# A change to a kernel

A Trainium2 kernel in raw Bass. Each change is traced through the code before it is run; then its result is given, and at the end why.

## The inputs

From the reference program:

~~~python
kernel_name = 'mk_adaln_d2_jaxref_r8_d8c63c'
~~~

The reference program's inputs, by name, type and shape:

~~~text
L0_attn_x: float32 [16, 256, 128]
L0_attn_Wattn: float32 [128, 384]
L0_attn_battn: float32 [384]
L0_attn_Wproj: float32 [128, 128]
L0_attn_bproj: float32 [128]
L0_attn_embk: float32 [128, 8]
L0_attn_embv: float32 [128, 8]
L0_ffn_gate_w: float32 [128, 8]
L0_ffn_c_fc: float32 [8, 128, 512]
L0_ffn_fc_bias: float32 [8, 1, 512]
L0_ffn_c_proj: float32 [8, 512, 128]
L0_ffn_proj_bias: float32 [8, 1, 128]
L0_c: float32 [16, 128]
L0_wmod: float32 [128, 768]
L1_attn_wq: float32 [128, 128]
L1_attn_bq: float32 [128]
L1_attn_wk: float32 [128, 128]
L1_attn_bk: float32 [128]
L1_attn_wv: float32 [128, 128]
L1_attn_bv: float32 [128]
L1_attn_wo: float32 [128, 128]
L1_attn_bo: float32 [128]
L1_attn_wi1: float32 [64, 128]
L1_attn_bi1: float32 [64]
L1_attn_wi2: float32 [1, 64]
L1_attn_bi2: float32 [1]
L1_ffn_Wr: float32 [128, 8]
L1_ffn_br: float32 [8]
L1_ffn_Wi: float32 [8, 128, 512]
L1_ffn_bi: float32 [8, 512]
L1_ffn_Wg: float32 [8, 128, 512]
L1_ffn_bg: float32 [8, 512]
L1_ffn_Wo: float32 [8, 512, 128]
L1_ffn_bo: float32 [8, 128]
L1_ffn_gamma: float32 [8, 128]
L1_ffn_beta: float32 [8, 128]
L1_c: float32 [16, 128]
L1_wmod: float32 [128, 768]
~~~

## The kernel

This version passes the check below. Parts that the changes do not touch are left out, as marked.

~~~python
from contextlib import ExitStack
import concourse.bass as bass
from concourse import mybir
ALU = mybir.AluOpType
ACT = mybir.ActivationFunctionType
AX = mybir.AxisListType
F32 = mybir.dt.float32
# ... lines 8 to 13 stand in the diff
NTOK = B * T
NT = NTOK // P
CH = 512
NCH = NTOK // CH
NREL = 128
LN_EPS = 1e-5
NEG = -2.0 ** 100
QK_SCALE = HD ** -0.5
GATE_FLOOR = 0.25
TB = 8
TILES = T // TB
HALVES = 2 * B
E = 8
def view(ap, offset, dims):
    return bass.AP(ap.tensor, ap.offset + offset, [list(ap.ap[0])] + dims)
def wait(eng, sem, value):
    if isinstance(value, int) and value <= 0:
        return
    eng.wait_ge(sem, value)
def phase_semaphore(nc, k, name):
    sem = nc.alloc_semaphore(name)
    k.semaphores.append(sem)
    return sem
# ... lines 37 to 43 left out
        self.eng, self.sem, self.n = eng, sem, 0
# ... lines 45 to 48 left out
def norm_phase(nc, k, name, layer, beside, r, counted):
    with ExitStack() as ctx:
        def sb(n, s, dt=F32):
            return ctx.enter_context(nc.sbuf_tensor(n + name, s, dt))
        def sem(n):
            return phase_semaphore(nc, k, n + name)
# ... lines 55 to 58 left out
        ps_out = ctx.enter_context(nc.psum_tensor("ps_out" + name, [P, 2, CH], F32))
        ps_rows = ctx.enter_context(nc.psum_tensor("ps_rows" + name, [P, 3, CH], F32))
# ... lines 61 to 149 left out
        def _(act):
# ... lines 151 to 154 left out
            def normalise(c):
                act.wait_ge(shift_ready, c // 2 + 1)
                wait(act, back, c - 2)
                for j in range(4):
                    t = 4 * c + j
                    m = act.activation(normed[:, c % 3, j * P:(j + 1) * P], k.x[:, t, :], ACT.Identity,
                                       scale=rstd[:, t:t + 1], bias=shift[:, t:t + 1])
                m.then_inc(norm_act, 1)
            def modulate(c):
                act.wait_ge(back, c + 1)
                for s in range(CH // T):
                    b = c * (CH // T) + s
                    m = act.activation(k.hT[:, b * T:(b + 1) * T], ps_out[:, c % 2, s * T:(s + 1) * T], ACT.Identity,
                                       scale=k.mod[:, layer, 3, b:b + 1], bias=k.mod[:, layer, 2, b:b + 1])
                m.then_inc(h_ready, 1)
            def copy_rows(c):
                act.wait_ge(rows_turned, 2 * c + 1)
                act.activation(r.rows[:, 4 * c:4 * c + 2, :], ps_rows[:, 2 * c % 3, 0:2 * (C + E)].rearrange("p (j c) -> p j c", j=2),
                               ACT.Copy).then_inc(r.rows_act, 1)
# ... lines 174 to 211 left out
def open_phase(nc, d, k, a):
    with ExitStack() as ctx:
        def sb(n, s, dt=F32):
            return ctx.enter_context(nc.sbuf_tensor(n, s, dt))
        def sem(n):
            return phase_semaphore(nc, k, n)
# ... lines 218 to 233 left out
        ps_g = ctx.enter_context(nc.psum_tensor("ps_g0", [P, 2, CH], F32))
        ps_h = ctx.enter_context(nc.psum_tensor("ps_h0", [P, 2, CH], F32))
        ps_q = ctx.enter_context(nc.psum_tensor("ps_q0", [P, CH], F32))
        ps_k = ctx.enter_context(nc.psum_tensor("ps_k0", [P, CH], F32))
        ps_v = ctx.enter_context(nc.psum_tensor("ps_v0", [P, CH], F32))
        ps_m = ctx.enter_context(nc.psum_tensor("ps_m0", [P, CH], F32))
# ... lines 240 to 306 left out
        def _(pool):
            step = Chain(pool, pool_step)
            step(pool.memset(k.ident[:, :], 0.0))
            pool.affine_select(out=k.ident[:, :], in_=k.ident[:, :], compare_op=ALU.not_equal, fill=1.0, base=0,
                               pattern=[[-1, P]], channel_multiplier=1).then_inc(ident_ready, 1)
# ... lines 312 to 315 left out
            pool.affine_select(out=flip[:, :], in_=flip[:, :], compare_op=ALU.not_equal, fill=1.0, base=1 - P,
                               pattern=[[1, P]], channel_multiplier=1).then_inc(flip_ready, 1)
            step(pool.iota(a.row_no[:, :], [[0, 1]], base=0, channel_multiplier=1))
            step(pool.iota(a.key_no[:, :, :], [[-BLOCK, 2], [1, PAIR]], base=0, channel_multiplier=0, allow_small_or_imprecise_dtypes=True))
            pool.sem_inc(iota_ready, 1)
            def band(out, pattern, width):
                step(pool.affine_select(out=out, in_=out, compare_op=ALU.is_ge, fill=0.0, base=0,
                                        pattern=pattern, channel_multiplier=1))
                step(pool.affine_select(out=out, in_=out, compare_op=ALU.is_ge, fill=0.0, base=width - 1,
                                        pattern=[[-s, n] for s, n in pattern], channel_multiplier=-1))
# ... lines 326 to 333 left out
            for p in range(4):
                q = view(a.head_rows[QUADRANT * p:QUADRANT * (p + 1), 0, :], 0, [[HD, 4], [1, HD]])
                step(pool.affine_select(out=q, in_=q, compare_op=ALU.is_ge, fill=0.0, base=0,
                                        pattern=[[-TB, 4], [0, HD]], channel_multiplier=1))
                step(pool.affine_select(out=q, in_=q, compare_op=ALU.is_ge, fill=0.0, base=TB - 1,
                                        pattern=[[TB, 4], [0, HD]], channel_multiplier=-1))
            step(pool.memset(a.own_query[:, :, :], 0.0))
            for p in range(4):
                for h in range(4):
                    q = a.own_query[QUADRANT * p:QUADRANT * (p + 1), p, :]
                    step(pool.affine_select(out=q, in_=q, compare_op=ALU.not_equal, fill=1.0, base=-TB * h,
                                            pattern=[[-1, TB]], channel_multiplier=1))
            step(pool.memset(a.query_ones[:, :, :, :], 0.0))
            for p in range(4):
                q = a.query_ones[QUADRANT * p:QUADRANT * (p + 1), :, :, :]
                step(pool.affine_select(out=q, in_=q, compare_op=ALU.not_equal, fill=1.0, base=0,
                                        pattern=[[-TB, 4], [0, 4], [-1, TB]], channel_multiplier=1))
# ... lines 351 to 353 left out
            step(pool.affine_select(out=own, in_=own, compare_op=ALU.is_ge, fill=0.0, base=-3 * HD,
                                    pattern=[[-4 * HD, 4], [HD, 4]], channel_multiplier=1))
            step(pool.affine_select(out=own, in_=own, compare_op=ALU.is_ge, fill=0.0, base=4 * HD - 1,
                                    pattern=[[4 * HD, 4], [-HD, 4]], channel_multiplier=-1))
            step(pool.memset(a.fold[:, :, :], 0.0))
            m = view(a.fold[:, 0, :], 0, [[5 * HD, 4], [1, HD]])
            for r in range(P // HD):
                step(pool.affine_select(out=m, in_=m, compare_op=ALU.not_equal, fill=1.0, base=-HD * r,
                                        pattern=[[0, 4], [-1, HD]], channel_multiplier=1))
# ... lines 363 to 377 left out
        def _(pe):
# ... lines 379 to 401 left out
            def modulation(l):
                pe.wait_ge(cond_copied, l + 1)
                pe.wait_ge(wmod_in[l], 16)
                for i, j in enumerate((0, 1, 3, 4)):
                    pe.matmul(ps_m[:, (4 * l + i + 2) * B:(4 * l + i + 3) * B], wmod[:, l, j * C:(j + 1) * C],
                              cond_T[:, l, :], start=True, stop=True, skip_group_check=True)
                pe.matmul(ps_g[0:B, l, 0:2 * C], cond_T[:, l, :], view(wmod[:, l, 2 * C:], 0, [[3 * C, 2], [1, C]]),
                          start=True, stop=True, skip_group_check=True).then_inc(mod_ready, 1)
# ... lines 410 to 428 left out
        def _(act):
            def modulate(n):
# ... lines 431 to 433 left out
                for s in range(CH // T):
                    b = n * (CH // T) + s
                    m = act.activation(k.hT[:, b * T:(b + 1) * T], ps_h[:, n % 2, s * T:(s + 1) * T], ACT.Identity,
                                       scale=k.mod[:, 0, 1, b:b + 1], bias=k.mod[:, 0, 0, b:b + 1])
# ... lines 438 to 442 left out
            def normalise(n):
                act.wait_ge(shift_ready, n + 1)
                wait(act, back, n - 1)
                for j in range(4):
                    t = 4 * n + j
                    m = act.activation(normed[:, n % 2, j * P:(j + 1) * P], x_rows[:, t, :], ACT.Identity,
                                       scale=rstd[:, t:t + 1], bias=shift[:, t:t + 1])
# ... lines 450 to 454 left out
            act.activation(cond_exp[:, :, :], cond[:, :, :], ACT.Exp, scale=-1.0).then_inc(exp_ready, 1)
# ... lines 456 to 465 left out
            act.activation(flip_v[:, :], ps_v[:, P:P + HD], ACT.Copy).then_inc(flip_copied, 1)
# ... lines 467 to 477 left out
        def _(dve):
# ... lines 479 to 517 left out
            step(dve.tensor_scalar(a.future[:, :, :], a.key_no[:, :, :], a.row_t[:, 0:1], NEG, ALU.is_gt, ALU.mult))
# ... lines 519 to 555 left out
def rel_attention_phase(nc, k, a):
    with ExitStack() as ctx:
        def sb(n, s, dt=F32):
            return ctx.enter_context(nc.sbuf_tensor(n, s, dt))
        def sem(n):
            return phase_semaphore(nc, k, n)
# ... lines 562 to 573 left out
        ps_s = ctx.enter_context(nc.psum_tensor("ps_s", [P, GROUPS, CH], F32))
        ps_t = ctx.enter_context(nc.psum_tensor("ps_t", [P, 2, CH], F32))
        ps_r = ctx.enter_context(nc.psum_tensor("ps_r", [P, CH], F32))
        ps_y = ctx.enter_context(nc.psum_tensor("ps_y", [P, 2, T], F32))
# ... lines 578 to 681 left out
        def _(pe):
            def scores(m):
# ... lines 684 to 689 left out
                for s in range(2):
                    for p in range(GROUPS):
                        seen = n - BLOCK * (1 - s)
                        pe.matmul(ps_s[:, p, s * n:s * n + seen], a.q_diag[rows(p), b % 2, 2 * j + s, :],
                                  a.kT[rows(p), b * T:b * T + seen], start=s == 0, stop=False, skip_group_check=True)
                for p in range(GROUPS):
                    pe.matmul(view(ps_s[:, p, :], n - PAIR, [[n, 2], [1, PAIR]]), a.query_rows[rows(p), :], a.future[rows(p), :, :],
                              start=False, stop=False, skip_group_check=True)
                for s in range(2):
                    for hp in range(2):
                        for i in range(4):
                            for z in range(2):
# ... lines 702 to 704 left out
                                x = pe.matmul(ps_s[rows(i), 2 * z + hp, s * n + near.start:s * n + near.stop],
                                              a.q_rel[64 * z:64 * (z + 1), b % 2, tile, hp, :],
                                              a.e_rel[64 * z:64 * (z + 1), at + near.start:at + near.stop], start=False, stop=True,
                                              skip_group_check=True)
# ... lines 709 to 720 left out
            def rel_values(m):
# ... lines 722 to 724 left out
                for w in range(4):
                    for ch in range(len(chunks(m))):
                        for g in range(4):
                            u = 2 * (w % 2) + g // 2
                            t0 = PAIR * j + 16 * w + 4 * g - P * ch
                            x = pe.matmul(ps_r[rows(g), 64 * w:64 * (w + 1)], a.ev[:, HD * (T - 4 - t0):HD * (T - t0)],
                                          view(probT[:, store(m, ch), 0, (2 * j + w // 2) % 4, :], u * QUADRANT + 4 * (g % 2),
                                               [[4 * P, 4], [TB, 4], [1, 4]]),
                                          start=w == 0 and ch == 0, stop=ch == len(chunks(m)) - 1, skip_group_check=True)
                x.then_inc(rel_done, 1)
            def values(b, half):
# ... lines 736 to 739 left out
                for h in range(4):
                    for ch in range(half + 1):
                        for p in range(GROUPS):
                            pe.matmul(ps_y[rows(p), 0, P * half:P * (half + 1)], v_diag[:, b % 2, ch, 4 * p + h, :],
                                      view(probT[:, half + ch, p, 0, :], TB * h, [[QUADRANT, 16], [1, TB]]),
                                      start=half == 0 and h == 0, stop=False, skip_group_check=True)
            def denominators(b):
                pe.wait_ge(inv_spread, b + 1)
                for p in range(GROUPS):
                    x = pe.matmul(ps_y[rows(p), 1, :], a.head_rows[:, :, :], inv_diag[:, p, :, :],
                                  start=False, stop=True, skip_group_check=True)
                x.then_inc(inv_turned, 1)
            def fold(b, half):
                u = 2 * b + half
                pe.wait_ge(rel_masked, 2 * (u + 1))
                for h in range(4):
                    for p in range(GROUPS):
                        x = pe.matmul(ps_y[rows(p), 0, P * half:P * (half + 1)], a.fold[:, h, :],
                                      rel_y[:, u % 3, :, 4 * p + h, :], start=False, stop=True, skip_group_check=True)
                x.then_inc(folded, 1)
            def project(b):
                pe.wait_ge(y_ready, b + 1)
                pe.wait_ge(wproj_ready, b + 1)
                for u in range(2):
                    x = pe.matmul(ps_y[:, 0, u * P:(u + 1) * P], y_T[:, b % 2, u * P:(u + 1) * P], wproj[:, b % 2, :],
                                  start=True, stop=True, skip_group_check=True)
# ... lines 766 to 809 left out
        def _(dve):
            def shift(m):
                n = keys(m)
                dve.wait_ge(score, m + 1)
                dve.tensor_reduce(neg_max[:, m % 2, :, :], split(ps_s[:, 0, :], m), AX.X, ALU.max, negate=True).then_inc(maxed, 1)
# ... lines 815 to 818 left out
            def row_sums(m):
                b, j = place(m)
                dve.wait_ge(expd, m + 1)
                dve.tensor_reduce(row_sum[:, b % 2, :, 2 * j:2 * j + 2], split(prob[:, m % 2, 0, :], m), AX.X, ALU.add).then_inc(summed, 1)
# ... lines 823 to 865 left out
        def _(act):
# ... lines 867 to 870 left out
            def copy(m):
                j, t = m % NP, turns(m)
                for unit in units(m):
                    act.wait_ge(turned, t + 1)
                    for row, to, n, ch, s in unit:
                        act.activation(probT[to:to + n, store(m, ch), :, (2 * j + s) % 4, :],
                                       ps_t[row:row + n, t % 2, :].rearrange("p (g c) -> p g c", g=GROUPS),
                                       ACT.Copy).then_inc(copied, 1)
                    t += 1
            def copy_rel(m):
                act.wait_ge(rel_done, m + 1)
                wait(act, rel_masked, m - 2)
                act.activation(rel_raw[:, m % 3, :], ps_r[:, 0:T], ACT.Copy).then_inc(rel_copied, 1)
# ... lines 884 to 898 left out
def sparse_loads(sp, d, a):
    def column(name, n):
# ... lines 901 to 904 left out
    sp.dma_start(a.bq[:, :], column("L1_attn_bq", P), allow_slow_non_contiguous=True).then_inc(a.w_in, 16)
    sp.dma_start(a.bi1[:, :], column("L1_attn_bi1", C // 2), allow_slow_non_contiguous=True).then_inc(a.w_in, 16)
# ... lines 907 to 914 left out
def middle_phase(nc, k, r, a):
    with ExitStack() as ctx:
        def sb(n, s, dt=F32):
            return ctx.enter_context(nc.sbuf_tensor(n, s, dt))
        def sem(n):
            return phase_semaphore(nc, k, n)
# ... lines 921 to 923 left out
        before = sb("before", [P, 2, T])
# ... lines 925 to 936 left out
        ps_out = ctx.enter_context(nc.psum_tensor("ps_out1", [P, CH], F32))
        ps_q = ctx.enter_context(nc.psum_tensor("ps_q1", [P, CH], F32))
        ps_kv = ctx.enter_context(nc.psum_tensor("ps_kv1", [P, 2, CH], F32))
        ps_i = ctx.enter_context(nc.psum_tensor("ps_i1", [P, CH], F32))
        ps_col = ctx.enter_context(nc.psum_tensor("ps_col1", [P, CH], F32))
        part = ctx.enter_context(nc.psum_tensor("ps_part1", [P, 2, 4, C], F32))
# ... lines 943 to 960 left out
        def _(pool):
# ... lines 962 to 970 left out
            step(pool.affine_select(out=before[:, :, :], in_=before[:, :, :], compare_op=ALU.is_gt, fill=0.0, base=0,
                                    pattern=[[P, 2], [-1, T]], channel_multiplier=1))
            step(pool.memset(a.head_mask[:, :], 1.0))
            for p in range(4):
                m = a.head_mask[4 * HD * p:4 * HD * (p + 1), :]
                step(pool.affine_select(out=m, in_=m, compare_op=ALU.is_ge, fill=0.0, base=0,
                                        pattern=[[-HD, 4]], channel_multiplier=1))
                step(pool.affine_select(out=m, in_=m, compare_op=ALU.is_ge, fill=0.0, base=HD - 1,
                                        pattern=[[HD, 4]], channel_multiplier=-1))
            pool.iota(a.places[:, :], [[1, KEPT]], base=0, channel_multiplier=0,
# ... lines 981 to 1034 left out
        def _(act):
            def weigh(n):
                act.wait_ge(rows_in[n], 16 * TOPK)
                wait(act, both_ready, 4 * (n - 1))
                for j in range(4):
                    t = 4 * n + j
                    act.activation(part[:, n % 2, j, :], got[:, 0, t, :], ACT.Copy, scale=r.weight[:, t:t + 1]).then_inc(part_ready, 1)
# ... lines 1042 to 1045 left out
            def normalize(n):
                act.wait_ge(shift_ready, n + 1)
                wait(act, back, n - 1)
                for j in range(4):
                    t = 4 * n + j
                    m = act.activation(normed[:, n % 2, j * P:(j + 1) * P], k.x[:, t, :], ACT.Identity,
                                       scale=rstd[:, t:t + 1], bias=shift[:, t:t + 1])
                m.then_inc(norm_done, 1)
            def modulate(n):
                act.wait_ge(back, n + 1)
                wait(act, kv_ready, 2 * (n - 1))
                for s in range(CH // T):
                    b = n * (CH // T) + s
                    m = act.activation(hT[:, n % 2, s * T:(s + 1) * T], ps_out[:, s * T:(s + 1) * T], ACT.Identity,
                                       scale=k.mod[:, 1, 1, b:b + 1], bias=k.mod[:, 1, 0, b:b + 1])
# ... lines 1061 to 1065 left out
            def queries(n):
                act.wait_ge(q_ready, n + 1)
                act.activation(a.qT[:, n * CH:(n + 1) * CH], ps_q[:, :], ACT.Identity, scale=QK_SCALE,
# ... lines 1069 to 1074 left out
            act.activation(w_T[:, :], ps_q[:, 0:3 * C], ACT.Copy).then_inc(w_copied, 1)
            act.activation(a.wo_T[:, :], ps_q[:, 3 * C:4 * C], ACT.Copy).then_inc(w_copied, 1)
            act.activation(wi1_T[:, :], ps_kv[:, 0, 0:C // 2], ACT.Copy).then_inc(w_copied, 1)
# ... lines 1078 to 1097 left out
        def _(dve):
# ... lines 1099 to 1132 left out
            def rank(n):
# ... lines 1134 to 1140 left out
                for j in range(4):
                    t = 4 * n + j
                    m = dve.scalar_tensor_tensor(out=compared[:, j, :], in0=imp_row[:, t // 2 * T:(t // 2 + 1) * T],
                                                 scalar=imp_col[:, t:t + 1], in1=before[:, t % 2, :],
                                                 op0=ALU.subtract, op1=ALU.is_gt, accum_out=a.rank[:, t:t + 1])
# ... lines 1146 to 1177 left out
def sparse_attention_phase(nc, k, a):
    with ExitStack() as ctx:
        def sb(n, s, dt=F32):
            return ctx.enter_context(nc.sbuf_tensor(n, s, dt))
        def sem(n):
            return phase_semaphore(nc, k, n)
# ... lines 1184 to 1196 left out
        ps_s = ctx.enter_context(nc.psum_tensor("ps_s1", [P, 4, CH], F32))
        ps_t = ctx.enter_context(nc.psum_tensor("ps_t1", [P, 2, CH], F32))
        ps_y = ctx.enter_context(nc.psum_tensor("ps_y1", [P, 2, T], F32))
        ps_g = ctx.enter_context(nc.psum_tensor("ps_g1", [P, CH], F32))
# ... lines 1201 to 1229 left out
        def _(pe):
# ... lines 1231 to 1259 left out
            def values(b, parts):
# ... lines 1261 to 1263 left out
                for c in parts:
                    for p in range(4):
                        pe.matmul(ps_y[group(p), 0, :], v_flat[:, b % 3, c, p, :], probT[:, b % 2, c, p, :],
                                  start=c == 0, stop=c == CHUNKS - 1, skip_group_check=True)
# ... lines 1268 to 1272 left out
            def project(b):
# ... lines 1274 to 1277 left out
                for u in range(2):
                    x = pe.matmul(ps_g[:, out_at + u * P:out_at + (u + 1) * P], y_T[:, b % 2, u * P:(u + 1) * P], wo[:, b % 2, :],
                                  start=True, stop=True, skip_group_check=True)
# ... lines 1281 to 1302 left out
        def _(dve):
            def shift(m):
                s = view(ps_s[:, 0, :], 0, [[CH, 4], [KEPT, 4], [1, KEPT]])
                dve.wait_ge(score, m + 1)
                dve.tensor_reduce(neg_max[:, m % 2, :, :], s, AX.X, ALU.max, negate=True).then_inc(maxed, 1)
# ... lines 1308 to 1312 left out
            def row_sums(m):
                dve.wait_ge(quarter_done, m + 1)
                dve.tensor_reduce(row_sum[:, m // 2 % 2, m % 2, :], quartered[:, m % 2, :, :], AX.X, ALU.add).then_inc(summed, 1)
# ... lines 1316 to 1339 left out
        def _(act):
            def split_values(b):
# ... lines 1342 to 1344 left out
                act.activation(k_rows[:, b % 2, :], ps_g[:, k_at:k_at + KEPT], ACT.Copy).then_inc(k_copied, 1)
                if b >= 2:
                    act.wait_ge(v_in[b % 2], 16 * len(pieces) * (b // 2))
                act.activation(v_rows[:, b % 2, :], ps_g[0:KEPT, v_at:v_at + C], ACT.Copy).then_inc(v_ready, 1)
# ... lines 1349 to 1352 left out
            def copy(m, parts):
                b, u = m // 2, m % 2
                for c in parts:
                    t, n = CHUNKS * m + c, flat_rows(c)
                    act.wait_ge(turned, t + 1)
                    act.activation(probT[0:n, b % 2, c, :, u * P:(u + 1) * P],
                                   ps_t[0:n, t % 2, :].rearrange("p (g q) -> p g q", g=4), ACT.Copy).then_inc(copied, 1)
            def copy_inv(b):
                act.wait_ge(y_done, b + 1)
                act.activation(inv_y[:, :], ps_y[:, 1, :], ACT.Copy).then_inc(inv_copied, 1)
# ... lines 1363 to 1378 left out
        def _(pool):
            def choose(b):
                wait(pool, gathered, b - 1)
                for ch in range(2):
                    m = pool.tensor_scalar(select[:, b % 2, ch, :], a.places[:, :], a.rank[:, 2 * b + ch:2 * b + ch + 1], None,
                                           ALU.is_equal)
# ... lines 1385 to 1429 left out
TOPK = 2
# ... lines 1431 to 1435 left out
SC = NTOK * TOPK // P + E - 1
PAIR_TILES = (SC - E) // 2
XTILES = PAIR_TILES + SC - 2 * PAIR_TILES
# ... lines 1439 to 1442 left out
KT = TOPK * NT
GROUP = 8
BATCHES = KT // GROUP
ROWS = 8
def route_tables(nc, k, r, name, gate_w, gate_b, weights):
# ... lines 1448 to 1451 left out
    def beside(block):
# ... lines 1453 to 1458 left out
                for g in range(FK):
                    sp.dma_start(r.fc_biases[:, :, f, g], b[:, g * P:(g + 1) * P].rearrange("e p -> p e"),
                                 allow_slow_non_contiguous=True).then_inc(r.tables_in, 16)
            for i, t in enumerate(weights.rows):
                sp.dma_start(r.out_rows[:, i, :, :], bass.AP(t.tensor, 0, [[0, P], [1, E * C]])).then_inc(r.tables_in, 16)
            for n in range(NCH):
                sp.wait_ge(r.rows_act, n + 1)
                sp.wait_ge(r.rows_dve, n + 1)
                sp.dma_start(k.h_dram[1:NTOK + 1, :].rearrange("(n p) c -> p n c", p=P)[:, 4 * n:4 * n + 4, :],
                             r.rows[:, 4 * n:4 * n + 4, 0:C]).then_inc(r.h_stored, 16)
                if n == 0:
                    sp.dma_start(k.h_dram[0:1, :], r.rows[0:1, 0, 0:C]).then_inc(r.h_stored, 16)
        @block.gpsimd
        def _(pool):
            step = Chain(pool, pool_step)
            def count(out, pattern, base=0, channel_multiplier=0):
                step(pool.iota(out, pattern, base=base, channel_multiplier=channel_multiplier,
                               allow_small_or_imprecise_dtypes=True))
            step(pool.memset(r.later[:, :], 0.0))
            step(pool.affine_select(out=r.later[:, :], in_=r.later[:, :], compare_op=ALU.is_gt, fill=-1.0, base=0,
                                    pattern=[[1, P]], channel_multiplier=-1))
            count(r.prio[:, :], [[-1, E]], base=E)
# ... lines 1481 to 1488 stand in the diff
            pool.sem_inc(r.const_ready, 1)
    return beside
def gather_rows(pool, k, r, j):
    slot = j % ROWS
    for h in range(halves(j)):
        c = first_half(j) + h
        pool.indirect_dma_start(out=r.x_rows[:, slot, h, :], out_offset=None, in_=k.h_dram,
                                in_offset=bass.IndirectOffsetOnAxis(ap=r.token[:, c:c + 1], axis=0)).then_inc(r.x_in[slot], 16)
def route_phase(nc, k, r, name, biased, capacity, weights):
    with ExitStack() as ctx:
        def sb(n, s, dt=F32):
            return ctx.enter_context(nc.sbuf_tensor(n + name, s, dt))
        def sem(n):
            return phase_semaphore(nc, k, n + name)
        logit = r.rows[:, :, C:C + E]
        hit = sb("hit", [P, TOPK, NT, E])
        eq = sb("eq", [P, NT, E])
        top = sb("top", [P, TOPK, NT])
        best = sb("best", [P, NT])
        gap, warm = sb("gap", [P, NT]), sb("warm_r", [P, 1])
        upto = sb("upto", [P, KT, E])
        rank = sb("rank_e", [P, KT, E])
        ranked = sb("ranked_e", [P, KT, E])
        keep = sb("keep", [P, KT])
        need = sb("need", [P, E])
        pairs_i, odd_i = sb("pairs_i", [P, E], I32), sb("odd_i", [P, E], I32)
        pairs, odd = sb("pairs", [P, E]), sb("odd", [P, E])
        past, past_odd = sb("past", [P, E]), sb("past_odd", [P, E])
        bound, top_half = sb("bound", [P, E]), sb("top_half", [P, 1])
        start, last = sb("start", [P, E]), sb("last", [P, E])
        late = sb("late", [P, KT, E])
        past_all = sb("past_all", [P, XTILES])
        more = sb("more", [P, E, MAXH])
# ... lines 1522 to 1541 stand in the diff
            if r.resident:
                for e in range(E):
                    for f, (w, _) in enumerate(weights.fc):
                        sp.dma_start(r.fc[:, e, f, :], w[e, :, :]).then_inc(r.weights_in, 16)
                    sp.dma_start(r.proj[:, e, :, :], weights.proj[e, :, :].rearrange("(f p) c -> p f c", p=P)).then_inc(r.weights_in, 16)
            sp.wait_ge(r.h_stored, 16 * (NCH + 1))
        @block.gpsimd
        def _(pool):
            pool.wait_ge(r.h_stored, 16 * (NCH + 1))
            pool.wait_ge(r.token_ready, 1)
            gather_rows(pool, k, r, 0)
        @block.tensor
        def _(pe):
            pe.wait_ge(r.const_ready, 1)
            pe.wait_ge(hit_ready, 1)
            h = hit[:, :, :, :].rearrange("p c t e -> p (c t e)")
            pe.matmul(ps[:, 0, :], later[:, :], h, start=True, stop=False)
            pe.wait_ge(upto_ready, 1)
            pe.matmul(ps[:, 1, 0:E], k.ones[:, :], upto[:, KT - 1, :], start=True, stop=True).then_inc(total_ready, 1)
# ... lines 1561 to 1572 stand in the diff
            act.wait_ge(gap_ready, 1)
            act.activation(gap[:, :], gap[:, :], ACT.Exp).then_inc(exp_ready, 1)
# ... lines 1575 to 1583 stand in the diff
            step = Chain(dve, dve_step)
            def over_e(v, n=NT):
                return view(v, 0, [[1, n], [0, E]])
            def for_all(v, n=NT):
                return view(v, 0, [[0, n], [1, E]])
            dve.wait_ge(r.rows_act, NCH)
            dve.wait_ge(r.const_ready, 1)
            dve.wait_ge(r.w_in, r.loads)
            if biased:
                step(dve.tensor_tensor(logit[:, :, :], logit[:, :, :], for_all(bias[:, :]), ALU.add))
            for c in range(TOPK):
                step(dve.tensor_reduce(top[:, c, :], logit[:, :, :], AX.X, ALU.max))
                step(dve.tensor_tensor(eq[:, :, :], logit[:, :, :], over_e(top[:, c, :]), ALU.is_equal))
                step(dve.tensor_tensor(eq[:, :, :], eq[:, :, :], for_all(prio[:, :]), ALU.mult))
                step(dve.tensor_reduce(best[:, :], eq[:, :, :], AX.X, ALU.max))
                step(dve.tensor_tensor(hit[:, c, :, :], eq[:, :, :], over_e(best[:, :]), ALU.is_equal))
                if c == 0:
                    step(dve.scalar_tensor_tensor(out=logit[:, :, :], in0=hit[:, 0, :, :], scalar=NEG, in1=logit[:, :, :],
                                                  op0=ALU.mult, op1=ALU.add))
            dve.tensor_tensor(gap[:, :], top[:, 1, :], top[:, 0, :], ALU.subtract).then_inc(gap_ready, 1)
            dve.sem_inc(hit_ready, 1)
            hits = hit[:, :, :, :].rearrange("p c t e -> p (c t) e")
            for e in range(E):
                m = dve.tensor_tensor_scan(view(upto[:, :, :], e, [[E, KT]]), k.ones[:, 0:KT],
                                           view(hits, e, [[E, KT]]), 0.0, ALU.mult, ALU.add)
            m.then_inc(upto_ready, 1)
            place = ps[:, 0, :].rearrange("p (n e) -> p n e", e=E)
# ... lines 1611 to 1613 left out
            step(dve.tensor_tensor(r.weight[:, NT:KT], r.weight[:, 0:NT], gap[:, :], ALU.mult))
            dve.wait_ge(total_ready, 1)
            step(dve.tensor_tensor(more[:, :, :], view(ps[:, 1, 0:E], 0, [[1, E], [0, MAXH]]), steps[:, :, :], ALU.is_gt))
            step(dve.tensor_reduce(need[:, :], more[:, :, :], AX.X, ALU.add))
            step(dve.tensor_copy(pairs_i[:, :], need[:, :]))
            step(dve.tensor_scalar(odd_i[:, :], pairs_i[:, :], 1, None, ALU.bitwise_and))
            step(dve.tensor_copy(odd[:, :], odd_i[:, :]))
            step(dve.tensor_tensor(pairs[:, :], need[:, :], odd[:, :], ALU.subtract))
            step(dve.tensor_tensor_scan(past[:, :], k.ones[:, 0:E], pairs[:, :], 0.0, ALU.mult, ALU.add))
            step(dve.tensor_tensor_scan(past_odd[:, :], k.ones[:, 0:E], odd[:, :], 0.0, ALU.mult, ALU.add))
            step(dve.tensor_scalar(top_half[:, :], past[:, E - 1:E], float(2 * PAIR_TILES), None, ALU.max))
            step(dve.tensor_scalar(past_odd[:, :], past_odd[:, :], top_half[:, 0:1], None, ALU.add))
            step(dve.tensor_scalar(bound[:, :], pairs[:, :], float(P), None, ALU.mult))
            step(dve.tensor_tensor(start[:, :], past[:, :], pairs[:, :], ALU.subtract))
            step(dve.tensor_scalar(start[:, :], start[:, :], float(P), None, ALU.mult))
            step(dve.tensor_tensor(last[:, :], past_odd[:, :], odd[:, :], ALU.subtract))
            step(dve.tensor_tensor(last[:, :], last[:, :], past[:, :], ALU.subtract))
            step(dve.tensor_scalar(last[:, :], last[:, :], float(P), None, ALU.mult))
            dve.wait_ge(rank_ready, 1)
            if capacity is not None:
                step(dve.tensor_tensor(ranked[:, :, :], place, hits, ALU.mult))
                step(dve.tensor_reduce(keep[:, :], ranked[:, :, :], AX.X, ALU.add))
            step(dve.tensor_tensor(late[:, :, :], place, for_all(bound[:, :], KT), ALU.is_ge))
            step(dve.tensor_tensor(late[:, :, :], late[:, :, :], for_all(last[:, :], KT), ALU.mult))
            step(dve.tensor_tensor(rank[:, :, :], place, for_all(start[:, :], KT), ALU.add))
            step(dve.tensor_tensor(rank[:, :, :], rank[:, :, :], late[:, :, :], ALU.add))
            step(dve.tensor_tensor(ranked[:, :, :], rank[:, :, :], hits, ALU.mult))
            step(dve.tensor_reduce(slot[:, :], ranked[:, :, :], AX.X, ALU.add))
# ... lines 1642 to 1658 stand in the diff
            step(dve.tensor_tensor(reached, at, for_all(past[:, :], XTILES), ALU.is_ge))
            step(dve.tensor_tensor(at, at, for_all(past_odd[:, :], XTILES), ALU.is_ge))
            step(dve.tensor_tensor(at, at, reached, ALU.add))
            step(dve.tensor_reduce(tile_e[:, :], at, AX.X, ALU.add))
            step(dve.tensor_tensor(tile_e[:, :], tile_e[:, :], past_all[:, :], ALU.add))
            step(dve.tensor_scalar(r.expert[:, :], tile_e[:, :], float(E - 1), None, ALU.min))
            if capacity is not None:
# ... lines 1666 to 1673 stand in the diff
                                          op0=ALU.is_equal, op1=ALU.mult))
            step(dve.scalar_tensor_tensor(out=r.dest[:, :], in0=owner[:, :], scalar=-1.0, in1=free[:, :],
                                          op0=ALU.add, op1=ALU.add))
UNROLL = 4
LEAD = 2
def choice_rows(sp, k, r, n):
    for c in range(TOPK):
        first = c * NT + 4 * n
        sp.dma_start(r.got[:, c, 4 * n:4 * n + 4, :],
                     k.y_dram.rearrange("(n p) c -> p n c", p=P)[:, first:first + 4, :]).then_inc(r.rows_in[n], 16)
def expert_phase(nc, k, r, name, weights, gated, ahead):
    nf = len(weights.fc)
    nr = len(weights.rows)
    nw = nf + 2
    resident = r.resident
    with ExitStack() as ctx:
        def sb(n, s, dt=F32):
            return ctx.enter_context(nc.sbuf_tensor(n + name, s, dt))
        def sem(n):
            return phase_semaphore(nc, k, n + name)
        fc = sb("fc", [P, UNROLL, nf, FF])
        proj = sb("proj", [P, UNROLL, FK, C])
# ... lines 1696 to 1702 left out
        ps_x = ctx.enter_context(nc.psum_tensor("ps_x" + name, [P, CH], F32))
        ps_h = ctx.enter_context(nc.psum_tensor("ps_h" + name, [P, nf, 2, 2, XS], F32))
        ps_o = ctx.enter_context(nc.psum_tensor("ps_o" + name, [P, 2, CH], F32))
# ... lines 1706 to 1722 left out
        def count(j):
            return j // UNROLL + 1
# ... lines 1725 to 1748 left out
        def _(pe):
            def first_layer(n):
# ... lines 1751 to 1753 left out
                else:
                    pe.wait_ge(w_in[slot], 16 * nw * count(n))
# ... lines 1756 to 1787 left out
        def _(act):
            def copy_weights(n):
# ... lines 1790 to 1793 left out
                act.activation(fc[:, s, :, :].rearrange("p l f -> p (l f)"), r.fc[:, bass.ds(e, 1), :, :].rearrange("p o l f -> p (o l f)"), ACT.Copy)
                act.activation(fc_bias[:, s, :], fc_biases[:, bass.ds(e, 1), :, :].rearrange("p o l f -> p (o l f)"), ACT.Copy)
                act.activation(proj[:, s, :, :].rearrange("p f c -> p (f c)"), r.proj[:, bass.ds(e, 1), :, :].rearrange("p o f c -> p (o f c)"),
                               ACT.Copy).then_inc(w_copied, 1)
# ... lines 1798 to 1804 left out
            for n in range(-1, XTILES + 1):
                if exists(n):
# ... lines 1807 to 1809 left out
                    for g in range(2):
                        for l in range(nf):
# ... lines 1812 to 1814 left out
                            for f in (2 * g, 2 * g + 1):
                                m = act.activation(out[:, slot % 2, f, 0:w], ps_h[:, l, g, f % 2, 0:w],
                                                   ACT.Tanh if l else ACT.Gelu, scale=0.5 if l else 1.0,
# ... lines 1818 to 1820 left out
                if exists(n):
                    act.wait_ge(x_turned, n + 1)
                    wait(act, fc_ready, 2 * nf * (n - 1))
                    act.activation(x_T[:, n % 2, 0:P * halves(n)], ps_x[:, 0:P * halves(n)], ACT.Copy).then_inc(x_copied, 1)
# ... lines 1825 to 1932 left out
def final_phase(nc, d, k, r):
    with ExitStack() as ctx:
        def sb(n, s, dt=F32):
            return ctx.enter_context(nc.sbuf_tensor(n, s, dt))
        def sem(n):
            return phase_semaphore(nc, k, n)
        got, rows_in = r.got, r.rows_in
        part = ctx.enter_context(nc.psum_tensor("ps_part_f", [P, 3, 4, C], F32))
# ... lines 1941 to 1947 left out
        def _(act):
            for n in range(NCH):
                act.wait_ge(rows_in[n], 16 * TOPK)
                wait(act, both_ready, 4 * (n - 2))
                for j in range(4):
                    t = 4 * n + j
                    act.activation(part[:, n % 3, j, :], got[:, 0, t, :], ACT.Copy, scale=r.weight[:, t:t + 1]).then_inc(part_ready, 1)
# ... lines 1955 to 1983 left out
            out = d["out"].rearrange("(n p) c -> p n c", p=P)
            for n in range(NCH):
                sp.wait_ge(added, n + 1)
                sp.dma_start(out[:, 4 * n:4 * n + 4, :], k.x[:, 4 * n:4 * n + 4, :]).then_inc(stored, 16)
            sp.wait_ge(stored, 16 * NCH)
def experts(nc, d, k, name, layer, gate_w, gate_b, capacity, weights, gated, ahead, then):
    with ExitStack() as ctx:
        def sb(n, s, dt=F32):
            return ctx.enter_context(nc.sbuf_tensor(n + name, s, dt))
        r = Place()
        r.weight, r.expert = sb("weight", [P, KT]), sb("expert", [P, XTILES], I32)
        r.token, r.dest = sb("token", [P, SC], I32), sb("dest", [P, SC], I32)
        r.x_rows = sb("x_rows", [P, ROWS, 2, C])
        r.x_in = [phase_semaphore(nc, k, f"x_in{i}_" + name) for i in range(ROWS)]
        r.token_ready = phase_semaphore(nc, k, "token_ready" + name)
        r.resident = True
        if r.resident:
            r.fc, r.proj = sb("fc_all", [P, E, len(weights.fc), FF]), sb("proj_all", [P, E, FK, C])
        r.fc_biases, r.out_rows = sb("fc_biases", [P, E, len(weights.fc), FK]), sb("out_rows", [P, len(weights.rows), E, C])
        with ExitStack() as early:
            def tb(n, s, dt=F32):
                return early.enter_context(nc.sbuf_tensor(n + name, s, dt))
# ... lines 2006 to 2013 stand in the diff
            route_phase(nc, k, r, name, gate_b is not None, capacity, weights)
        r.got = sb("got", [P, TOPK, NT, C])
        r.gates, r.gates_in, r.gates_at = sb("gates", [P, B, C]), phase_semaphore(nc, k, "gates_in_" + name), (3 * layer + 2) * C
        r.rows_in = [phase_semaphore(nc, k, f"rows_in{n}_" + name) for n in range(NCH)]
        expert_phase(nc, k, r, "_x" + name, weights, gated, ahead)
        then(r)
def layer0_experts(nc, d, k, ahead, then):
    w = Place()
    w.fc = [(d["L0_ffn_c_fc"], d["L0_ffn_fc_bias"].rearrange("e o f -> (e o) f"))]
    w.proj = d["L0_ffn_c_proj"]
    w.rows = [d["L0_ffn_proj_bias"]]
    experts(nc, d, k, "_m0", 0, d["L0_ffn_gate_w"], None, CAPACITY, w, False, ahead, then)
def layers_between(nc, d, k):
    with ExitStack() as ctx:
        def sb(n, s, dt=F32):
            return ctx.enter_context(nc.sbuf_tensor(n, s, dt))
        a = Place()
        a.qT, a.kv = sb("qT1", [P, NTOK]), sb("kv1", [P, NT, 2 * C])
        a.wo_T = sb("wo_T", [P, C])
        a.rank, a.places = sb("rank", [P, NT]), sb("places", [P, KEPT])
        a.head_mask = sb("head_mask1", [P, 4])
        with ExitStack() as early:
            def tb(n, s):
                return early.enter_context(nc.sbuf_tensor(n, s, F32))
            a.w_rows = tb("w_rows1", [P, 4, C])
            a.wi1_rows, a.wi2, a.bi2 = tb("wi1_rows", [C // 2, C]), tb("wi2", [C // 2, 1]), tb("bi2", [P, 1])
            a.bq, a.bi1, a.bkv = tb("bq1", [P, 1]), tb("bi1", [C // 2, 1]), tb("bkv1", [P, 2 * C])
# ... lines 2041 to 2059 left out
def build(nc, d):
    with ExitStack() as ctx:
        def sb(n, s, dt=F32):
            return ctx.enter_context(nc.sbuf_tensor(n, s, dt))
# ... lines 2064 to 2071 left out
        k.y_dram = nc.dram_tensor("y_dram", (TOPK * NTOK + SC * P, C), F32, kind="Internal").ap()
# ... lines 2073 to 2075 left out
def layer0_attention(nc, d, k):
    with ExitStack() as ctx:
        def sb(n, s, dt=F32):
            return ctx.enter_context(nc.sbuf_tensor(n, s, dt))
# ... lines 2080 to 2098 left out
        with ExitStack() as early:
            def tb(n, s):
                return early.enter_context(nc.sbuf_tensor(n, s, F32))
            k.hT = tb("hT0", [P, NTOK])
            a.wqkv, a.bqk, a.bv, a.far = tb("wqkv0", [P, 3 * C]), tb("bqk0", [P, 2]), tb("bv0", [P, C]), tb("far", [P, 3])
            a.line_k = tb("line_k", [HD, LINE_W])
# ... lines 2105 to 2127 left out
~~~

## The check

Each version is built for the chip and then run in the instruction-level simulator with its race detector on. The run must end, and the outputs must be finite and agree with the reference within bounds. A version can fail by a data race, a semaphore race, a deadlock, NaN or inf, wrong values, a read of memory that it has not written, or a refusal by the build. The simulator fills memory that was never written with NaN and refuses most reads of bytes that still belong to an earlier tile.

## Change 1, to the kernel above

~~~diff
--- before.py
+++ after.py
@@ -8,6 +8,7 @@
 I32 = mybir.dt.int32
 U32 = mybir.dt.uint32
 BF16 = mybir.dt.bfloat16
+F16 = mybir.dt.float16
 P = 128
 B, T, C, H = 16, 256, 128, 16
 HD = C // H
@@ -1481,8 +1482,8 @@
             count(r.steps[:, :, :], [[0, E], [P, MAXH]])
             count(r.lane[:, :, :], [[1, P], [0, GROUP]])
             count(r.column[:, :, :], [[1, SC], [0, GROUP]])
-            count(r.tile_id[:, :], [[P, KT]])
-            count(r.lane_id[:, :], [[0, 1]], base=1, channel_multiplier=1)
+            count(r.low_id[:, :], [[P, BATCHES]], base=1, channel_multiplier=1)
+            count(r.high_id[:, :], [[BATCHES * P, GROUP]])
             count(r.slot_id[:, :], [[P, SC]], base=TOPK * NTOK + 1, channel_multiplier=1)
             count(r.tile_no[:, 0:PAIR_TILES, :], [[2, PAIR_TILES], [0, E]])
             count(r.tile_no[:, PAIR_TILES:XTILES, :], [[1, XTILES - PAIR_TILES], [0, E]], base=2 * PAIR_TILES)
@@ -1522,20 +1523,21 @@
         slot = sb("slot_f", [P, KT])
         tile_e = sb("tile_e", [P, XTILES])
         slot_i, part_i = sb("slot_i", [P, KT], I32), sb("part_i", [P, 2, KT], I32)
-        part_f = sb("part_f", [P, 2, KT], BF16)
-        lane_hit = sb("lane_hit", [P, 2, P, GROUP], BF16)
-        column_eq = sb("column_eq", [P, 2, SC, GROUP], BF16)
-        column_id = sb("column_id", [P, 2, 2, SC, GROUP], BF16)
+        part_f = sb("part_f", [P, 2, BATCHES, GROUP], F16)
+        lane_hit = sb("lane_hit", [P, 2, P, GROUP], F16)
+        column_eq = sb("column_eq", [P, 2, SC, GROUP], F16)
+        column_id = sb("column_id", [P, 2, GROUP, SC], F16)
+        high = sb("high", [P, GROUP, SC])
         owner = sb("owner", [P, SC])
         second, free = sb("second", [P, SC]), sb("free", [P, SC])
-        ps = ctx.enter_context(nc.psum_tensor("ps_route" + name, [P, 3, CH], F32))
+        ps = ctx.enter_context(nc.psum_tensor("ps_route" + name, [P, 4, CH], F32))
         bias, prio, later, steps, tile_no = r.bias, r.prio, r.later, r.steps, r.tile_no
-        lane, column, tile_id, lane_id, slot_id = r.lane, r.column, r.tile_id, r.lane_id, r.slot_id
+        lane, column, low_id, high_id, slot_id = r.lane, r.column, r.low_id, r.high_id, r.slot_id
         dve_step = sem("dve_step")
         gap_ready, exp_ready, hit_ready, upto_ready = sem("gap_ready"), sem("exp_ready"), sem("hit_ready"), sem("upto_ready")
         total_ready, rank_ready = sem("total_ready"), sem("rank_ready")
         lane_ready, eq_ready, placed = sem("lane_ready"), sem("eq_ready"), sem("placed")
-        lane_id_ready, tile_id_ready = sem("lane_id_ready"), sem("tile_id_ready")
+        id_ready = sem("id_ready")
         block = ctx.enter_context(nc.Block())
         @block.sync
         def _(sp):
@@ -1561,12 +1563,10 @@
             pe.matmul(ps[:, 0, :], k.ones[:, :], upto[:, :, :].rearrange("p n e -> p (n e)"), start=False, stop=True).then_inc(rank_ready, 1)
             for g in range(BATCHES):
                 pe.wait_ge(lane_ready, g + 1)
-                pe.wait_ge(lane_id_ready, g + 1)
-                pe.wait_ge(tile_id_ready, g + 1)
+                pe.wait_ge(id_ready, g + 1)
                 for i in range(GROUP):
-                    n = GROUP * g + i
-                    m = pe.matmul(ps[:, 2, 0:2 * SC], lane_hit[:, g % 2, :, i],
-                                  view(column_id[:, g % 2, :, :, :], i, [[GROUP, 2 * SC]]), start=n == 0, stop=n == KT - 1)
+                    m = pe.matmul(ps[:, 2 + i // 4, i % 4 * SC:(i % 4 + 1) * SC], lane_hit[:, g % 2, :, i], column_id[:, g % 2, i, :],
+                                  start=g == 0, stop=g == BATCHES - 1, skip_group_check=True)
                 m.then_inc(placed, 1)
         @block.scalar
         def _(act):
@@ -1575,9 +1575,8 @@
             for g in range(BATCHES):
                 act.wait_ge(eq_ready, g + 1)
                 wait(act, placed, g - 1)
-                act.activation(column_id[:, g % 2, 0, :, :].rearrange("p s i -> p (s i)"),
-                               column_eq[:, g % 2, :, :].rearrange("p s i -> p (s i)"), ACT.Copy,
-                               scale=lane_id[:, 0:1]).then_inc(lane_id_ready, 1)
+                act.activation(view(column_id[:, g % 2, :, :], 0, [[1, SC], [SC, GROUP]]), column_eq[:, g % 2, :, :], ACT.Copy,
+                               scale=low_id[:, g:g + 1]).then_inc(id_ready, 1)
             act.activation(warm[:, :], k.eps[:, 0:1], ACT.Gelu)
         @block.vector
         def _(dve):
@@ -1642,17 +1641,16 @@
             step(dve.tensor_copy(slot_i[:, :], slot[:, :]))
             step(dve.tensor_scalar(part_i[:, 0, :], slot_i[:, :], P.bit_length() - 1, None, ALU.logical_shift_right))
             step(dve.tensor_scalar(part_i[:, 1, :], slot_i[:, :], P - 1, None, ALU.bitwise_and))
-            step(dve.tensor_copy(part_f[:, :, :], part_i[:, :, :]))
+            for q in range(2):
+                m = dve.tensor_copy(part_f[:, q, :, :], view(part_i[:, q, :], 0, [[1, BATCHES], [BATCHES, GROUP]]))
+            step(m)
             for g in range(BATCHES):
-                wait(dve, lane_id_ready, g - 1)
+                wait(dve, id_ready, g - 1)
                 dve.tensor_tensor(column_eq[:, g % 2, :, :], column[:, :, :],
-                                  view(part_f[:, 0, :], GROUP * g, [[0, SC], [1, GROUP]]), ALU.is_equal).then_inc(eq_ready, 1)
+                                  view(part_f[:, 0, g, :], 0, [[0, SC], [1, GROUP]]), ALU.is_equal).then_inc(eq_ready, 1)
                 wait(dve, placed, g - 1)
                 dve.tensor_tensor(lane_hit[:, g % 2, :, :], lane[:, :, :],
-                                  view(part_f[:, 1, :], GROUP * g, [[0, P], [1, GROUP]]), ALU.is_equal).then_inc(lane_ready, 1)
-                dve.wait_ge(eq_ready, g + 1)
-                dve.tensor_tensor(column_id[:, g % 2, 1, :, :], column_eq[:, g % 2, :, :],
-                                  view(tile_id[:, :], GROUP * g, [[0, SC], [1, GROUP]]), ALU.mult).then_inc(tile_id_ready, 1)
+                                  view(part_f[:, 1, g, :], 0, [[0, P], [1, GROUP]]), ALU.is_equal).then_inc(lane_ready, 1)
             at = tile_no[:, :, :]
             reached = view(late[:, 0, :], 0, [[E, XTILES], [1, E]])
             step(dve.tensor_scalar(past_all[:, :], view(at, 0, [[E, XTILES]]), top_half[:, 0:1], -float(E), ALU.is_ge, ALU.mult))
@@ -1666,8 +1664,12 @@
                 step(dve.scalar_tensor_tensor(out=r.weight[:, :], in0=keep[:, :], scalar=float(capacity), in1=r.weight[:, :],
                                               op0=ALU.is_lt, op1=ALU.mult))
             dve.wait_ge(placed, BATCHES)
-            step(dve.tensor_copy(owner[:, :], ps[:, 2, 0:SC]))
-            step(dve.tensor_tensor(owner[:, :], owner[:, :], ps[:, 2, SC:2 * SC], ALU.add))
+            lows = view(ps[:, 2, :], 0, [[CH, 2], [SC, 4], [1, SC]])
+            highs = view(high[:, :, :], 0, [[4 * SC, 2], [SC, 4], [1, SC]])
+            step(dve.scalar_tensor_tensor(out=highs, in0=lows, scalar=0.0, in1=view(high_id[:, :], 0, [[4, 2], [1, 4], [0, SC]]),
+                                          op0=ALU.is_gt, op1=ALU.mult))
+            step(dve.tensor_tensor(highs, highs, lows, ALU.add))
+            step(dve.tensor_reduce(owner[:, :], view(high[:, :, :], 0, [[1, SC], [SC, GROUP]]), AX.X, ALU.add))
             step(dve.tensor_scalar(second[:, :], owner[:, :], float(NTOK), float(-NTOK), ALU.is_gt, ALU.mult))
             dve.tensor_tensor(r.token[:, :], owner[:, :], second[:, :], ALU.add).then_inc(r.token_ready, 1)
             step(dve.scalar_tensor_tensor(out=free[:, :], in0=owner[:, :], scalar=0.0, in1=slot_id[:, :],
@@ -2006,8 +2008,8 @@
             k.hT = tb("hT", [P, NTOK])
             r.w, r.bias, r.prio, r.later = tb("gate_w", [P, E]), tb("gate_b", [P, E]), tb("prio", [P, E]), tb("earlier", [P, P])
             r.steps, r.tile_no = tb("steps", [P, E, MAXH]), tb("tile_no", [P, XTILES, E])
-            r.lane, r.column = tb("lane", [P, P, GROUP], BF16), tb("column", [P, SC, GROUP], BF16)
-            r.tile_id, r.lane_id = tb("tile_id", [P, KT], BF16), tb("lane_id", [P, 1])
+            r.lane, r.column = tb("lane", [P, P, GROUP], F16), tb("column", [P, SC, GROUP], F16)
+            r.low_id, r.high_id = tb("low_id", [P, BATCHES]), tb("high_id", [P, GROUP])
             r.slot_id = tb("slot_id", [P, SC])
             r.rows = tb("h_rows", [P, NT, C + E])
             norm_phase(nc, k, "_n" + name, layer, route_tables(nc, k, r, name, gate_w, gate_b, weights), r, layer == 0)
~~~

### Trace

1. The diff, hunk by hunk.
 - F16 is added as a dtype name.
 - The iotas for tile_id and lane_id become `low_id` [P, BATCHES] and `high_id` [P, GROUP].
 - part_f, lane_hit, column_eq and column_id become F16. column_id turns into [P, 2, GROUP, SC], `high` is added, and ps_route grows from 3 banks to 4. One semaphore, id_ready, replaces two.
 - PE: eight separate outputs of SC columns in banks 2 and 3, with `start=g == 0`.
 - ACT: one scaled copy writes column_id.
 - DVE: part_f is reordered, and the tile_id multiply and its eq_ready wait go.
 - DVE: owner is now built from lows, highs and a reduction.
 - The tables are allocated under the new names.

2. Constants. NTOK = 4096, NT = 32, KT = 64, GROUP = 8, BATCHES = 8. SC = 64 + 7 = 71, XTILES = 40.

3. Ids. `view(part_i[:, q, :], 0, [[1, BATCHES], [BATCHES, GROUP]])` places tile n = g + 8i at (g, i). low_id[p, g] = 128g + p + 1 runs from 1 to 1024, and high_id[i] = 1024i. The sum is 128(g + 8i) + p + 1, which is the old id. Every integer to 1024 is exact in fp16, as are slot columns up to 70 and lanes up to 127. The arithmetic agrees.

4. New names. low_id and high_id are written by pool `count` before `pool.sem_inc(r.const_ready, 1)`. DVE waits `dve.wait_ge(r.const_ready, 1)` before its first use. ACT reads low_id only after eq_ready, which DVE raises after that wait, so the write is ordered before both reads.

5. Does dropping `dve.wait_ge(eq_ready, g + 1)` expose anything? It guarded only the removed multiply, whose input was column_eq. ACT still has `act.wait_ge(eq_ready, g + 1)`. Nothing else used it.

6. Slot reuse.
 - g = 0 and 1: no waits bind.
 - g = 2: DVE waits id_ready ≥ 1 before rewriting column_eq slot 0, so ACT has finished batch 0. It waits placed ≥ 1 before lane_hit slot 0. ACT waits placed ≥ 1 before column_id slot 0.
 - g = 7: the waits are for 6, meaning batch 5, the last user of slot 1, is done.
 - PE waits lane_ready and id_ready ≥ g + 1. Each semaphore has one incrementing engine. The order is closed, and nothing waits in a ring.

7. part_f is written by two copies, with only the second passed to `step(m)`. The vector queue is strict FIFO, and the second copy's increment is waited on before the first comparison. The first copy is thus an earlier instruction with another between it and its reader; the Trainium skill says one intervening DVE op also removes the stale read.

8. Legality and space. ps_route has four banks of 2 KiB. An output of 71 columns ends at most at column 284, inside one bank. lows steps CH within a partition, reaching bank 3 of the same tensor. The scalar_tensor_tensor has one PSUM input and one SBUF input, which is allowed. column_id shrinks from 4544 to 2272 bytes and high adds 8·71·4 = 2272, so SBUF growth is about nil.

9. Do the eight accumulation groups keep their sums? The line is
 `m = pe.matmul(ps[:, 2 + i // 4, i % 4 * SC:(i % 4 + 1) * SC], ..., start=g == 0, stop=g == BATCHES - 1, skip_group_check=True)`.
 At g = 0, all of i = 0..3 start in bank 2 with M = 128, hence in all four quadrants. The Trainium skill's PSUM page states that a first_mm matmul clears the written bits of the whole 2 KiB bank on the quadrants it writes, and that a second open group with first_mm there makes the first group's next matmul overwrite.
 - g = 0, i = 0: clears the bank, writes columns 0..70, sets their bits.
 - i = 1: clears the bank again, including 0..70, and sets 71..141.
 - i = 2: clears, sets 142..212.
 - i = 3: clears, sets 213..283. Only these bits remain.
 - g = 1, i = 0, start False: bits clear on 0..70, so batch 0's values are overwritten. The same holds for i = 1 and 2. i = 3 accumulates.
 - g = 2..7: every bit is set, so all accumulate.
 Bank 3 behaves alike: i = 4, 5, 6 lose batch 0 and i = 7 keeps it. `skip_group_check=True` silences a check of groups, not the bits.

10. Is bank-wide clearing really relied on elsewhere? In scores, `start=s == 0` starts columns 0.. and the s = 1 matmuls write later columns of the same bank with start False, expecting an overwrite. That passing code agrees with a bank-wide clear.

11. What is lost: tiles n = 0, 8, 16, 32, 40, 48, that is 768 of the 8192 pairs. Their slots get low sum 0, `is_gt` gives 0 for the high part, and owner is 0.

12. Following owner = 0. token = 0, so row 0 of h_dram is gathered, which is written. For dest, free = slot_id and dest = slot_id − 1, a scratch row at or beyond TOPK·NTOK = 8192. So no slot sends its result to y_dram rows 0..127 (n = 0), nor to those of the other five tiles.

13. choice_rows then loads `k.y_dram` rows for n = 0..63 into got. In the earlier version every pair owned a slot, and so had its row scattered; capacity only zeroes a weight. Now 768 rows of the first use (layer 0) have no writer in the printed lines. y_dram is an Internal DRAM tensor, and unwritten memory holds NaN. The scatter itself and lines 2073 to 2075 are left out, so an initial fill cannot be excluded; with one, the result would be finite wrong values.

14. From got, `act.activation(part[:, n % 2, j, :], got[:, 0, t, :], ACT.Copy, scale=r.weight[:, t:t + 1])` carries NaN into the residual for tile 0. A zero weight would not remove it, since NaN times 0 is NaN.

15. Weighing. Ordering, ids, operands and space hold. The bank-wide clear is certain on every schedule, since matmuls run in program order. It drops 768 owners, leaves their y_dram rows unwritten, and the first visible effect is expected to be NaN from those rows. A report as unwritten memory or as finite wrong values is less likely. Forecast: failure, NaN first.

Verdict before the run: it produces NaN or inf (chance of passing: 3 in 100).

### Result

The version produced NaN or inf.

~~~text
NonfiniteError: y_dram has 16384 nan elements, 25%
~~~

## Trying a fix

Step 9 found it: three starts in each bank clear earlier groups' bits. The message's 16384 elements are tile 0, 128 rows of C = 128, a quarter of the four tiles `choice_rows` loads. Repair: one start per bank; later groups meet clear bits and overwrite. No other printed group needs this.

~~~diff
--- before.py
+++ after.py
@@ -1567,5 +1567,5 @@
                 for i in range(GROUP):
                     m = pe.matmul(ps[:, 2 + i // 4, i % 4 * SC:(i % 4 + 1) * SC], lane_hit[:, g % 2, :, i], column_id[:, g % 2, i, :],
-                                  start=g == 0, stop=g == BATCHES - 1, skip_group_check=True)
+                                  start=g == 0 and i % 4 == 0, stop=g == BATCHES - 1, skip_group_check=True)
                 m.then_inc(placed, 1)
         @block.scalar
~~~

At g = 0 only i = 0 and i = 4 clear banks 2 and 3. The other six outputs use disjoint columns, find clear bits and overwrite; from g = 1 all eight accumulate. Every pair then owns a slot again and tile 0 is written. Space and semaphore counts stay the same. The remaining risk is a value fault later in the owner arithmetic that the NaN hid, which steps 3 and 8 make unlikely. Chance of passing: 94 in 100.

The patched version passed the check.

The pass confirms that one start per bank keeps batch 0's sums; the patched version was not run on a chip. It cures the fault with no added wait and gives up no part of the change. "The message's 16384 elements are tile 0" is a likely reading, since the scatter and the calls of `choice_rows` are left out: tile 32, loaded with c = 1, or another lost tile gives the same count.

## Why change 1 failed

The deciding rule is from the Trainium skill's PSUM page: a `first_mm` matmul clears the written bits of its whole 2 KiB bank on the quadrants it writes, and a matmul without it overwrites where a bit is clear. Before the change one group over 142 columns was started once, by `start=n == 0`, so no second start met an open group.

A chip is harmed too: the page measures the same clearing, without an error, so those rows would keep stale contents (not run).

The trace in hindsight. Step 9 decided it, by applying the bank-wide clear to the four starts per bank; steps 11 to 13 carried it to unwritten `y_dram` rows. Recounted: n = g + 8i, six lost tiles, 768 of 8192 pairs, columns 213..283 surviving in each bank, and 2272 bytes for `high` all hold.

Step 13 rested partly on left-out lines, the scatter and a possible initial fill of `y_dram`; the NaN count fits one lost tile in a four-tile load, with neither writer nor fill, but does not say which tile. Step 14's spread into the residual was not seen, since the message names `y_dram` itself. The patched version keeps the orderings of steps 4 to 7 unchanged, and its pass showed no second fault.

To carry over. When several accumulation groups are open at once in one PSUM bank and quadrant, check that no `start=True` is issued there between another group's first and last matmul. Groups on disjoint columns can share one start, on the first matmul issued there; on trn2 a VectorE memset to 0.0 with no start at all also works. Disjoint columns alone do not protect the earlier groups from a later start, and `skip_group_check=True` leaves the bits as they are.
